# A change to a kernel

A Trainium2 kernel in raw Bass. Each change is traced through the code before it is run; then its result is given, and at the end why.

## The inputs

From the reference program:

~~~python
kernel_name = 'mk_adaln_d2_jaxref_r8_8c1278'
~~~

The reference program's inputs, by name, type and shape:

~~~text
L0_attn_x: float32 [8, 256, 128]
L0_attn_W_dkv: float32 [128, 32]
L0_attn_W_uk: float32 [32, 512]
L0_attn_W_uv: float32 [32, 512]
L0_attn_W_dq: float32 [128, 64]
L0_attn_W_uq: float32 [64, 512]
L0_attn_W_qr: float32 [64, 256]
L0_attn_W_kr: float32 [128, 32]
L0_attn_W_out: float32 [512, 128]
L0_attn_idx_wq: float32 [128, 256]
L0_attn_idx_wk: float32 [128, 64]
L0_attn_idx_w: float32 [4]
L0_attn_raw_delta: float32 [16]
L0_ffn_wqkv: float32 [2, 128, 1536]
L0_ffn_q_scale: float32 [2, 64]
L0_ffn_k_scale: float32 [2, 64]
L0_ffn_wo: float32 [2, 512, 128]
L0_ffn_ln_g: float32 [2, 128]
L0_ffn_ln_b: float32 [2, 128]
L0_ffn_w1: float32 [2, 128, 682]
L0_ffn_b1: float32 [2, 682]
L0_ffn_w2: float32 [2, 341, 128]
L0_ffn_b2: float32 [2, 128]
L0_c: float32 [8, 128]
L0_wmod: float32 [128, 768]
L1_attn_W_qkv: float32 [384, 128]
L1_attn_b_qkv: float32 [384]
L1_attn_W_out: float32 [128, 128]
L1_attn_b_out: float32 [128]
L1_ffn_gate_w: float32 [16, 128]
L1_ffn_expert_bias: float32 [16]
L1_ffn_w_gate: float32 [16, 128, 128]
L1_ffn_w_up: float32 [16, 128, 128]
L1_ffn_w_down: float32 [16, 128, 128]
L1_ffn_shared_gate_w: float32 [128, 128]
L1_ffn_shared_up_w: float32 [128, 128]
L1_ffn_shared_down_w: float32 [128, 128]
L1_c: float32 [8, 128]
L1_wmod: float32 [128, 768]
~~~

## The kernel

This version passes the check below. Parts that the changes do not touch are left out, as marked.

~~~python
import math
from contextlib import ExitStack
import numpy as np
import concourse.bass as bass
from concourse import mybir
F32 = mybir.dt.float32
BF16 = mybir.dt.bfloat16
U32 = mybir.dt.uint32
ALU = mybir.AluOpType
ACT = mybir.ActivationFunctionType
AX = mybir.AxisListType
P = 128
B, L, D = 8, 256, 128
NB = 2
PASSES = B // NB
NT = NB * L // P
W = NB * L
H, DH, DR, DC, DQ = 8, 64, 32, 32, 64
IH = 4
LW, RANKS = 64, 32
GT = L - LW
GP = 4
NG = GT // GP
GF = DC + 2 * DR
WIN = 64
HID = 341
SETUP = ("weights_loaded", "cols_set", "setup_exp", "c_act_ready", "delta_ready", "delta_sin", "mod_mm", "absorb_mm",
         "setup_done", "dve_setup_step", "act_setup_step")
ACROSS = ("x_loaded", "y_stored")
HC = [128, 128, 85]
E1, TOPK = 16, 8
H1, D1 = 16, 8
WMAX = 192
EXCLUDED, FORWARD, TAKEN = -3.0e38, -1.0e30, -3.4e38
MASKED = -1.0e30
SCALE_A = float(DH + DR) ** -0.5
SCALE_1 = 1.0 / math.sqrt(D1)
ROUTE = 2.826
WARM = (0, 0, 0, 0, 0)
LN_AND_EXP = "natural_log_exp_and_others"
LN_SHIFT = 65536.0
def shape_constants():
# ... lines 43 to 51 left out
    rank = np.arange(LW, LW + RANKS).astype(f)[None, :] * np.tile(theta, 2)[:, None]
# ... lines 53 to 82 left out
    c["pick"] = np.tile(np.eye(E1, dtype=f), (3, 1))
# ... lines 84 to 86 left out
    def __init__(self, eng, sem):
        self.eng, self.sem, self.n = eng, sem, 0
    def mark(self, ins):
        ins.then_inc(self.sem, 1)
        self.n += 1
        return self.n
    def wait(self, n=None):
        self.eng.wait_ge(self.sem, self.n if n is None else n)
    def link(self, ins):
        self.mark(ins)
        self.wait()
def program(nc, A, out, idx_scratch, score_scratch):
    ctx = ExitStack()
    with ctx:
        def sb(name, shape, dt=F32):
            return ctx.enter_context(nc.sbuf_tensor(name, shape, dt))
        done = ctx.enter_context(nc.semaphore("pass_done"))
        go = {n: ctx.enter_context(nc.semaphore("go_" + n)) for n in ("sp", "act", "dve", "pe")}
        sems = {}
        def sig(name):
            if name not in sems:
                sems[name] = ctx.enter_context(nc.semaphore(name))
            return sems[name]
        SAf = sb("SAf", [P, 4096])
        loads = []
        def weight(name, shape, src=None):
            t = sb("w_" + name, shape)
            loads.append((t[tuple(slice(None) for _ in shape)], A[name] if src is None else src))
            return t
# ... lines 116 to 127 left out
        w_q2 = weight("w_q2", [DQ, H * DC + H * DR])
# ... lines 129 to 157 left out
        gsc = region[:, parts[2]:parts[3]].rearrange("p (i n) -> p i n", i=3)
# ... lines 159 to 197 left out
        cqT = sb("cqT", [DQ, W])
# ... lines 199 to 205 left out
        kv_part = [sb(n, [P, NT, GF], BF16) for n in ("kv_hi", "kv_mid", "kv_lo")]
# ... lines 207 to 221 left out
        hot0 = kto[:, 0:3072].bitcast(BF16)
# ... lines 223 to 227 left out
        hot1 = big[:, 0:LW * RANKS // 2].bitcast(BF16)
# ... lines 229 to 240 left out
        PT = sb("PT", [P, 4, 512])
# ... lines 242 to 251 left out
        ps = ctx.enter_context(nc.psum_tensor("ps", [P, 8, 512], F32))
        def pass_end(eng, name):
            eng.drain().then_inc(done, 1)
            eng.wait_ge(go[name], 1)
            eng.sem_clear(go[name])
        def cols(k):
            return slice(P * k, P * k + P)
        def bcols(b):
            return slice(L * b, L * b + L)
        def keys(T):
            return P if T == 0 else WMAX
        def key_cols(b, T):
            return slice(L * b, L * b + P) if T == 0 else slice(L * b + LW, L * b + L)
        def SA(a, T, width):
            if a < 4 and a >= 2:
                first = GT * H + (a - 2) * H * (P + RANKS)
                flat = wide[:, first:first + H * width]
            else:
                flat = SAf[:, 2048 * T:2048 * T + H * width]
            return flat.rearrange("p (h n) -> p h n", h=H)
        def bc(ap, axis, n):
            v = ap.unsqueeze(axis)
            shape = list(v.shape)
            shape[axis] = n
            return v.broadcast_to(shape)
# ... lines 277 to 283 left out
        def probs1(u):
            return SAf[:, 1024 * (u % 4):1024 * (u % 4) + 1024].rearrange("p (e n) -> p e n", e=4)
        def turned_copy1(eng, u, which, done_):
            z = 2 * u + which
            eng.wait_ge(sig("l1_turned"), z + 1)
            if u >= 2:
                eng.wait_ge(sig("l1_pv"), u - 1)
            if which == 0:
                ins = eng.activation(PT[:, z % 4, :], ps[:, 4 + z % 3, :], ACT.Copy)
            else:
                ins = eng.tensor_copy(PT[:, z % 4, :], ps[:, 4 + z % 3, :])
            ins.then_inc(sig(done_), 1)
        def turn_bank(a, u):
            return (4, 5, 4, 4)[u] if a < 4 else (4, 5, 6, 4)[u]
        UNITS = {0: [(0, 0), (4, 0)], 1: [(0, 0), (0, 1), (4, 0), (4, 1)]}
        UNITS_BEFORE = [0, 2, 6, 8]
        block = ctx.enter_context(nc.Block())
        @block.sync
        def _(sp):
# ... lines 303 to 311 left out
            with sp.Fori(0, PASSES) as it:
# ... lines 313 to 325 left out
                def save_scores(b):
                    for n in range(3):
                        sp.wait_ge(sig("gsc_ready"), 3 * b + n + 1)
                        to = score_scratch[b, n, :].rearrange("(m q c) -> q m c", q=4, c=512)
                        sp.dma_start(to, gsc[:, n, :]).then_inc(sig("gsc_saved"), 16)
                def scores_back(b, T):
                    sp.wait_ge(sig("gsc_saved"), 48 * (b + 1))
                    sp.wait_ge(sig("hot_ready"), 2 * NB)
                    if b > 0:
                        sp.wait_ge(sig("gathT_mm"), 3 * NB)
                    for n in ([0] if T == 0 else [1, 2]):
                        p0 = LW if n == 0 else LW * (n - 1)
                        for t in range(GP):
                            own = score_scratch[b, n, :].rearrange("(t h g u r) -> t u g h r", t=GP, h=H, g=16, u=GP)
                            sp.dma_start(SA(2 * b + T, T, keys(T) + RANKS)[p0 + t:p0 + LW:GP, :, keys(T):], own[t, t])\
                              .then_inc(sig(f"gsc_back_{b}_{T}"), 16)
                def probs_out(b, T):
                    sp.wait_ge(sig("att_prob"), 2 * (2 * b + T + 1))
                    if b > 0:
                        sp.wait_ge(sig("xg_turned"), b)
                    for n in ([0] if T == 0 else [1, 2]):
                        p0 = LW if n == 0 else LW * (n - 1)
                        for t in range(GP):
                            sp.dma_start(xg[:, n, RANKS * t:RANKS * t + RANKS],
                                         SA(2 * b + T, T, keys(T) + RANKS)[p0 + t:p0 + LW:GP, :, keys(T):])\
                              .then_inc(sig(f"xg_loaded{T}"), 16)
# ... lines 352 to 370 left out
        def _(dve):
# ... lines 372 to 377 left out
            st.mark(dve.memset(kaT[:, :, :], 0.0))
            dve.wait_ge(sig("weights_loaded"), 16 * (len(loads) + len(rows)))
            dve.wait_ge(sig("setup_exp"), 3)
            st.link(dve.tensor_scalar(c_den[:, :, :], c_den[:, :, :], 1.0, None, ALU.add))
# ... lines 382 to 429 left out
            with dve.Fori(0, PASSES) as it:
                st = Steps(dve, sig("dve_step"))
                st.link(dve.tensor_copy(mod[:, :, :], modT[:, :, bass.ds(NB * it, NB)]))
                def layernorm(n, src, modulate, nout):
                    dve.wait_ge(sig("ln_mean"), n + 1)
                    dve.tensor_tensor(xc, src, ps[:, 0, :], ALU.subtract).then_inc(sig("ln_centered"), 1)
                    dve.wait_ge(sig("ln_centered"), n + 1)
                    dve.wait_ge(sig("ln_rstd"), n + 1)
                    st.link(dve.tensor_tensor(xc, xc, rstd, ALU.mult))
                    modulate()
                def by_batch(c, s, dst):
                    def go_():
                        for b in range(NB):
                            dve.tensor_scalar(dst[:, bcols(b)], xc[:, bcols(b)], mod[:, c, b:b + 1], mod[:, s, b:b + 1],
                                              ALU.mult, ALU.add).then_inc(sig("ln_out"), 1)
                    return go_
# ... lines 446 to 465 left out
                def tile_norm(a, T, width):
                    for half in range(2):
                        hs = slice(4 * half, 4 * half + 4)
                        dve.wait_ge(sig("att_exp"), 2 * a + half + 1)
                        st.link(dve.reciprocal(rl[:, a % 4, hs], ls[:, a % 4, hs]))
                        v = SA(a, T, width)[:, hs, :]
                        dve.tensor_tensor(v, v, bc(rl[:, a % 4, hs], 2, width), ALU.mult).then_inc(sig("att_prob"), 1)
                def tile_pt(a, T):
                    for u in range(len(UNITS[T])):
                        if u % 2:
                            dve.wait_ge(sig("pt_mm"), 12 * (a // 4) + UNITS_BEFORE[a % 4] + u + 1)
                            rows_ = P if UNITS[T][u][1] == 0 else LW
                            dve.tensor_copy(PT[0:rows_, u, :], ps[0:rows_, turn_bank(a, u), :]).then_inc(sig("pt_dve"), 1)
                dve.wait_ge(sig("xT_copied"), 1)
                layernorm(0, xT[:, :], by_batch(1, 0, hT), 2)
                dve.wait_ge(sig("kr_abs"), 1)
                kvp = ps[:, 6, 0:NT * (DC + DR)].rearrange("p (k n) -> p k n", k=NT)
                n = NT * (DC + DR)
                st.mark(dve.tensor_copy(kr_raw[:, :, :], kvp[:, :, DC:]))
                st.mark(dve.tensor_copy(kvsrc[:, :, 0:DC], kvp[:, :, 0:DC]))
# ... lines 486 to 520 left out
                for b in range(NB):
                    dve.wait_ge(sig(f"idx_spread{b}"), 16)
                    if b > 0:
                        dve.wait_ge(sig("gather_mm"), 12 * b)
                    else:
                        dve.wait_ge(sig("kv_split"), 5)
                    dve.tensor_scalar(hot0[:, :], idxb[b], source[:, 0:1], None, ALU.is_equal).then_inc(sig("hot_ready"), 1)
                    dve.tensor_scalar(hot1[:, :], idxb[b][:, 2 * LW * RANKS:], source[:, 1:2], None, ALU.is_equal)\
                       .then_inc(sig("hot_ready"), 1)
                    dve.wait_ge(sig("hot_ready"), 2 * b + 2)
                    if b > 0:
                        dve.wait_ge(sig("gscore_mm"), 3 * b)
                        dve.wait_ge(sig("gathT_mm"), 3 * b)
                    for g in range(12):
                        dve.wait_ge(sig("gather_mm"), 12 * b + g + 1)
                        dve.tensor_tensor(gath[:, 512 * g:512 * g + 512].rearrange("p (t r) -> p t r", r=RANKS),
                                          ps[0:GF, 2 + g % 2, :].rearrange("p (t r) -> p t r", r=RANKS),
                                          bc(rank_tab[:, :], 1, 16), ALU.mult).then_inc(sig("gath_evac"), 1)
                for a in range(2 * NB + 2):
                    b, T = a // 2, a % 2
                    if a < 2 * NB:
                        if T == 0:
                            st.link(dve.memset(SA(a, 0, P + RANKS)[0:LW, :, P:], MASKED))
                        tile_scores(a, T, keys(T) + RANKS, mask_a, None,
                                    (sig(f"gsc_back_{b}_{T}"), 64 * (1 + T)))
                    if a >= 2:
                        tile_pt(a - 2, T)
                    if 0 < a <= 2 * NB:
                        tile_norm(a - 1, 1 - T, keys(1 - T) + RANKS)
# ... lines 550 to 559 left out
                def shift(n):
                    v = fT[:, :].rearrange("p (b t) -> p b t", b=NB)
                    dve.tensor_copy(sh[0:64, :, :], v[0:64, :, :]).then_inc(sig("shifted"), 1)
                    dve.tensor_copy(sh[64:P, :, 1:L], v[64:P, :, 0:L - 1]).then_inc(sig("shifted"), 1)
                    dve.wait_ge(sig("shifted"), 2 * n + 2)
                for l in range(2):
                    shift(2 * l)
                    for k in range(NT):
                        T = k % 2
# ... lines 569 to 609 left out
                    def affine():
                        dve.tensor_scalar(hT[:, :], xc, ln_gb[:, l, 0:1], ln_gb[:, l, 1:2], ALU.mult, ALU.add)\
                           .then_inc(sig("ln_out"), 1)
# ... lines 613 to 693 left out
        def _(act):
            st = Steps(act, sig("act_setup_step"))
            act.wait_ge(sig("weights_loaded"), 16 * (len(loads) + len(rows)))
            act.wait_ge(sig("cols_set"), 4)
            act.activation(c_den[:, :, :], cT[:, :, :], ACT.Exp, scale=-1.0).then_inc(sig("setup_exp"), 1)
# ... lines 699 to 705 left out
            with act.Fori(0, PASSES) as it:
                st = Steps(act, sig("act_step"))
                act.preload_act_table_set(LN_AND_EXP)
                act.wait_ge(sig("x_turned"), 1)
                act.activation(xT[:, :], ps[:, 0, :], ACT.Copy).then_inc(sig("xT_copied"), 1)
                def layernorm(n):
                    act.wait_ge(sig("ln_centered"), n + 1)
                    act.activation(sq, xc, ACT.Square).then_inc(sig("ln_squared"), 1)
                    act.wait_ge(sig("ln_var"), n + 1)
                    st.link(act.activation(rstd, ps[:, 1, :], ACT.Ln, bias=eps_col[:, :]))
                    act.activation(rstd, rstd, ACT.Exp, scale=-0.5).then_inc(sig("ln_rstd"), 1)
                def tile_exp(a, T, width, scale):
                    for h in range(H):
                        if h % 4 == 0:
                            act.wait_ge(sig("att_bias"), 2 * a + h // 4 + 1)
                        v = SA(a, T, width)[:, h, :]
                        ins = act.activation(v, v, ACT.Exp, bias=nb[:, a % 4, h:h + 1],
                                             scale=SCALE_A if scale is None else scale[:, h:h + 1],
                                             accum_out=ls[:, a % 4, h:h + 1])
                        if h % 4 == 3:
                            ins.then_inc(sig("att_exp"), 1)
                def tile_pt(a, T):
                    for u in range(0, len(UNITS[T]), 2):
                        act.wait_ge(sig("pt_mm"), 12 * (a // 4) + UNITS_BEFORE[a % 4] + u + 1)
                        act.activation(PT[:, u, :], ps[:, turn_bank(a, u), :], ACT.Copy)\
                           .then_inc(sig("pt_act"), 1)
                def tile_out(a, dst):
                    act.wait_ge(sig("att_pv"), a + 1)
                    n = dst.shape[1]
                    act.activation(dst[:, :, cols(a % 4)], ps[:, 7, 0:n * P].rearrange("p (i n) -> p i n", i=n), ACT.Copy)\
                       .then_inc(sig("o_copied"), 1)
                layernorm(0)
                for i, (dst, bank) in enumerate(((kiT, 3), (qiT[:, 0, :], 4), (qiT[:, 1, :], 5))):
                    act.wait_ge(sig("a_proj"), i + 1)
                    act.activation(dst, ps[:, bank, :], ACT.Copy).then_inc(sig("a_copied"), 1)
                act.wait_ge(sig("a_proj"), 4)
                act.activation(cqT[:, :], ps[0:DQ, 2, :], ACT.Copy).then_inc(sig("a_copied"), 1)
                act.wait_ge(sig("kv_proj"), 1)
                kvp = ps[:, 6, 0:NT * (DC + DR)].rearrange("p (k n) -> p k n", k=NT)
                act.activation(kr_abs[:, :, :], kvp[:, :, DC:], ACT.Abs).then_inc(sig("kr_abs"), 1)
                act.wait_ge(sig("kr_abs"), 1)
# ... lines 747 to 755 left out
                act.wait_ge(sig("kaT_turned"), 1)
                def split_copy(i, src, n):
                    if n > 0:
                        act.wait_ge(sig("kv_split"), n)
                    act.activation(kv_part[i][:, :, :], src, ACT.Copy).then_inc(sig("kv_split"), 1)
                act.wait_ge(sig("kvsrc_ready"), 1)
                split_copy(0, kvsrc[:, :, :], 0)
                for s in range(2):
                    r = slice(DH * s, DH * s + DH)
                    act.activation(kaT[r, s, :], ps[r, 7, :], ACT.Copy).then_inc(sig("ka_copied"), 1)
                def query_parts(k):
                    q_abs, q_mu = q_tmp[k % 2][0:2]
                    raw = ps[:, 5 + k % 2, 0:H * DR]
                    act.wait_ge(sig("q2_mm"), k + 1)
                    if k >= 2:
                        act.wait_ge(sig("q_ready"), 3 * (k - 1))
                        act.wait_ge(sig("q_turned"), k - 1)
                    st.link(act.activation(q_abs, raw, ACT.Abs))
                    st.link(act.activation(q_abs, q_abs, ACT.Exp, scale=-1.0))
                    act.activation(q_mu, raw, ACT.Relu).then_inc(sig("q2_log"), 1)
                    act.activation(q_abs, q_abs, ACT.Ln, bias=one_col[:, :]).then_inc(sig("q2_log"), 1)
                    lat = ps[:, k % 2, 0:256].rearrange("p (h n) -> p h n", h=H)
                    act.activation(qa[k % 2][:, :, 0:DC], lat, ACT.Copy).then_inc(sig("q_latent"), 1)
                    act.activation(qb[k % 2][:, :, 0:DC], lat, ACT.Copy).then_inc(sig("q_latent"), 1)
                query_parts(0)
                split_copy(1, kv_rem[:, 0, :, :], 2)
                for k in range(NT):
                    if k == 0:
                        act.wait_ge(sig("y_stored"), 16)
                        act.sem_clear(sig("y_stored"))
                    if k + 1 < NT:
                        query_parts(k + 1)
                    if k == 1:
                        split_copy(2, kv_rem[:, 1, :, :], 4)
                    act.wait_ge(sig("q_turned"), k + 1)
                    act.activation(qaT[:, :, cols(k)], ps[:, 2, :].rearrange("p (i n) -> p i n", i=4), ACT.Copy)\
                       .then_inc(sig("qa_copied"), 1)
                    t0, t1, p0 = (0, LW, LW) if k % 2 == 0 else (LW, GT, 0)
                    for i in range(2):
                        src = ps[0:GF, 3 + i, :].rearrange("p (h t) -> p t h", h=4)[:, p0:P, :]
                        act.activation(qbT[:, k // 2, t0:t1, 4 * i:4 * i + 4], src, ACT.Copy).then_inc(sig("qb_copied"), 1)
                for b in range(NB):
                    if b > 0:
                        act.wait_ge(sig("gsc_saved"), 48 * b)
                    for n in range(3):
                        act.wait_ge(sig("gathT_mm"), 3 * b + n + 1)
                        act.activation(gathT[:, b, 16 * n:16 * n + 16, :],
                                       ps[:, (3 * b + n) % 2, :].rearrange("p (j c) -> p j c", c=DC), ACT.Copy)\
                           .then_inc(sig("gathT_ready"), 1)
                        act.wait_ge(sig("gscore_mm"), 3 * b + n + 1)
                        act.activation(gsc[:, n, :], ps[:, 5 + n, :], ACT.Copy).then_inc(sig("gsc_ready"), 1)
                def gathered(b):
                    act.wait_ge(sig("xg_turned"), b + 1)
                    act.wait_ge(sig("pdiag_zero"), 1)
                    for t in range(GP):
                        part = slice(RANKS * t, RANKS * t + RANKS)
                        act.activation(pdiag[part, :, t, :], ps[part, 2, 0:3 * P].rearrange("p (j h) -> p j h", h=H),
                                       ACT.Copy).then_inc(sig("pdiag_ready"), 1)
                    if b > 0:
                        act.wait_ge(sig("a_out"), 2 * b)
                    for n in range(3):
                        act.wait_ge(sig("og_mm"), 3 * b + n + 1)
                        act.activation(og[:, 64 * n:64 * n + 64, :],
                                       ps[0:DC, 3 - n % 2, :].rearrange("p (t h) -> p t h", h=H), ACT.Copy)\
                           .then_inc(sig("og_ready"), 1)
                for a in range(2 * NB + 2):
                    T = a % 2
# ... lines 823 to 826 left out
                    if 0 < a <= 2 * NB:
                        tile_pt(a - 1, 1 - T)
                    if a >= 3 and T == 1:
                        gathered((a - 3) // 2)
                layernorm(1)
                for l in range(2):
                    def values(b, c):
                        act.wait_ge(sig("v_mm"), 6 * l + 3 * b + c + 1)
                        r = LW if c == 2 else P
                        act.activation(vt[0:r, b, c, :], ps[0:r, 4 + c % 2, :], ACT.Copy).then_inc(sig("v_copied"), 1)
                    def squares(k):
                        m = NT * l + k
                        act.wait_ge(sig("qk_mm"), m + 1)
                        if k >= 2:
                            act.wait_ge(sig("ssq_ready"), m - 1)
                        act.activation(SAf[:, 1024 * (k % 2):1024 * (k % 2) + 1024]
                                       .rearrange("p (s n) -> p s n", s=2),
                                       ps[:, 2 * (k % 2):2 * (k % 2) + 2, :], ACT.Square).then_inc(sig("qk_squared"), 1)
                    squares(0)
                    for k in range(NT):
# ... lines 847 to 859 left out
                        qt = ps[:, 6, :].rearrange("p (i n) -> p i n", i=4)
                        act.activation(q_half[0:DH, :, 0, cols(k)], qt[0:DH], ACT.Copy).then_inc(sig("q_copied"), 1)
                        act.activation(q_half[DH:P, :, 1, cols(k)], qt[DH:P], ACT.Copy).then_inc(sig("q_copied"), 1)
                        act.activation(kT[:, :, cols(k)], ps[:, 7, :].rearrange("p (i n) -> p i n", i=4), ACT.Copy)\
                           .then_inc(sig("k_copied"), 1)
                    for k in range(NT):
# ... lines 866 to 903 left out
                act.wait_ge(sig("l1_recip_turned"), 1)
                act.activation(combT[:, :], ps[0:H1, 0, :], ACT.Copy).then_inc(sig("l1_recip_copied"), 1)
                act.wait_ge(sig("l1_recip_mm"), 1)
                act.activation(xc, ps[:, 1, :], ACT.Copy).then_inc(sig("l1_recip_wide"), 1)
                layernorm(5)
                act.wait_ge(sig("route_mm"), 1)
                act.activation(rt[:, 0, :], ps[:, 7, 0:NT * E1], ACT.Exp, scale=-1.0).then_inc(sig("route_exp"), 1)
                act.wait_ge(sig("comb_turned"), 1)
                act.activation(combS, ps[0:3 * E1, 7, :], ACT.Copy).then_inc(sig("comb_copied"), 1)
                for e in range(E1 + 1):
                    act.wait_ge(sig("e_gate"), e + 1)
# ... lines 915 to 917 left out
                act.wait_ge(sig("y_turned"), 1)
                act.activation(y_tok[:, :, :], ps[:, 7, :].rearrange("p (k n) -> p k n", k=NT), ACT.Copy).then_inc(sig("y_ready"), 1)
                pass_end(act, "act")
        @block.tensor
        def _(pe):
            mm = pe.matmul
            def keep_warm(bank, n):
                w = ident[:, :].bitcast(BF16)
                for _ in range(n):
                    mm(ps[:, bank, 0:2 * P], w[:, 0:P], w, start=True, stop=True)
            pe.wait_ge(sig("weights_loaded"), 16 * (len(loads) + len(rows)))
            for h in range(H):
                last = mm(ps[0:DQ, 1, DC * h:DC * h + DC], uqT[:, h, :], ukT[:, h, :], start=True, stop=True)
# ... lines 931 to 947 left out
            with pe.Fori(0, PASSES) as it:
# ... lines 949 to 953 left out
                def layernorm(n, src):
                    mm(ps[:, 0, :], mean_mat[:, :], src, start=True, stop=True).then_inc(sig("ln_mean"), 1)
                    keep_warm(1, WARM[0])
                    pe.wait_ge(sig("ln_squared"), n + 1)
                    mm(ps[:, 1, :], mean_mat[:, :], sq, start=True, stop=True).then_inc(sig("ln_var"), 1)
                    keep_warm(0, WARM[1])
                def tile_scores(a, T, queries_of, keys_of):
                    k, n = a % 4, keys(T)
                    for h in range(H):
                        last = mm(ps[:, h // 2, n * (h % 2):n * (h % 2) + n], queries_of(h, cols(k)),
                                  keys_of(h, key_cols(k // 2, T)), start=True, stop=True)
                        if h % 2:
                            last.then_inc(sig("att_mm"), 1)
                def tile_pt(a, T, width):
                    keep_warm(4, WARM[3])
                    for u, (h0, c) in enumerate(UNITS[T]):
                        first, n = (0, P) if c == 0 else (P, LW)
                        pe.wait_ge(sig("att_prob"), 2 * a + h0 // 4 + 1)
                        if u == 3 or (u == 2 and a < 4):
                            pe.wait_ge(sig("pt_act"), pt_act(a) + (2 if u == 3 and a < 4 else 1))
                        for i in range(4):
                            last = pe.transpose(ps[0:n, turn_bank(a, u), P * i:P * i + P],
                                                SA(a, T, width)[:, h0 + i, first:first + n], ident[:, :])
                        last.then_inc(sig("pt_mm"), 1)
                def pt_act(a):
                    return 6 * (a // 4) + UNITS_BEFORE[a % 4] // 2
# ... lines 980 to 998 left out
                for w, bank, r in ((w_ki[:, :], 3, P), (w_qi[:, 0:P], 4, P), (w_qi[:, P:], 5, P), (w_dq[:, :], 2, DQ)):
                    mm(ps[0:r, bank, :], w, hT[:, :], start=True, stop=True).then_inc(sig("a_proj"), 1)
                n = DC + DR
                for k in range(NT):
                    mm(ps[:, 6, n * k:n * k + n], hT[:, cols(k)], w_kv[:, :], start=True, stop=True)
                for b in range(NB):
                    mm(ps[:, 6, n * NT + DC * b:n * NT + DC * b + DC], hT[:, L * b + LW:L * b + LW + P], w_kv[:, 0:DC],
# ... lines 1006 to 1011 left out
                for k in range(NT):
# ... lines 1013 to 1016 left out
                    for h in (0, 2, 1, 3):
                        r = slice(DH * (h % 2), DH * (h % 2) + DH)
                        last = mm(ps[:, 2 + 2 * (k % 2) + h % 2, n * (h // 2):n * (h // 2) + n], qiT[r, h // 2, cols(k)],
                                  kiT[r, L * b:L * b + n], start=True, stop=True)
                    last.then_inc(sig("iscore_mm"), 1)
                pe.wait_ge(sig("ka_ready"), 2)
                for k in range(NT):
                    last = pe.transpose(ps[:, 7, cols(k)], ka[:, k, :, :].rearrange("p s n -> p (s n)"), ident[:, :])
                last.then_inc(sig("kaT_turned"), 1)
                pe.wait_ge(sig("irel"), 2 * NT)
                def queries_raw(k):
                    if k >= 2:
                        pe.wait_ge(sig("q2_log"), 2 * k - 2)
                        pe.wait_ge(sig("q_latent"), 2 * k - 2)
                    mm(ps[:, k % 2, 0:H * DC], cqT[:, cols(k)], w_q2[:, 0:H * DC], start=True, stop=True)
                    mm(ps[:, 5 + k % 2, 0:H * DR], cqT[:, cols(k)], w_q2[:, H * DC:], start=True, stop=True)\
                      .then_inc(sig("q2_mm"), 1)
                queries_raw(0)
                for k in range(NT):
                    if k + 1 < NT:
                        queries_raw(k + 1)
                    if k > 0:
                        pe.wait_ge(sig("qa_copied"), k)
                        pe.wait_ge(sig("qb_copied"), 2 * k)
                    keep_warm(2, WARM[4])
                    pe.wait_ge(sig("q_ready"), 3 * k + 3)
                    pe.wait_ge(sig("q_latent"), 2 * k + 2)
                    for i in range(4):
                        pe.transpose(ps[:, 2, P * i:P * i + P],
                                     qa[k % 2][:, 2 * i:2 * i + 2, :].rearrange("p h n -> p (h n)"), ident[:, :])
                    for h in range(H):
                        last = pe.transpose(ps[0:GF, 3 + h // 4, P * (h % 4):P * (h % 4) + P], qb[k % 2][:, h, :], ident[:, :])
                    last.then_inc(sig("q_turned"), 1)
                pe.wait_ge(sig("kv_split"), 5)
                pe.wait_ge(sig("qa_copied"), NT)
                pe.wait_ge(sig("qb_copied"), 2 * NT)
                for b in range(NB):
                    pe.wait_ge(sig("hot_ready"), 2 * b + 2)
                    for g in range(12):
                        if 12 * b + g >= 2:
                            pe.wait_ge(sig("gath_evac"), 12 * b + g - 1)
                        terms = [(kv_part[i][:, 2 * b, :], hot0[:, 512 * g:512 * g + 512]) for i in range(3)]
                        if g >= 8:
                            terms += [(kv_part[i][:, 2 * b + 1, :], hot1[:, 512 * (g - 8):512 * (g - 8) + 512])
                                      for i in range(3)]
                        for i, (l_, r_) in enumerate(terms):
                            last = mm(ps[0:GF, 2 + g % 2, :], l_, r_, start=(i == 0), stop=(i == len(terms) - 1))
                        last.then_inc(sig("gather_mm"), 1)
                    for n in range(3):
                        pe.wait_ge(sig("gath_evac"), 12 * b + 4 * n + 4)
                        if b > 0:
                            pe.wait_ge(sig("gsc_ready"), 3 * (b - 1) + n + 1)
                        for blk in range(4):
                            for q in range(4):
                                t = 64 * n + 16 * q + 4 * blk
                                last = mm(ps[32 * q:32 * q + 32, 5 + n, P * blk:P * blk + P],
                                          qbT[:, b, t:t + GP, :].rearrange("p t h -> p (t h)"),
                                          gath[:, RANKS * t:RANKS * t + P], start=True, stop=True)
                        last.then_inc(sig("gscore_mm"), 1)
                        if 3 * b + n >= 2:
                            pe.wait_ge(sig("gathT_ready"), 3 * b + n - 1)
                        for j in range(16):
                            c0 = P * (16 * n + j)
                            last = pe.transpose(ps[:, (3 * b + n) % 2, DC * j:DC * j + DC], gath[0:DC, c0:c0 + P], ident[0:DC, 0:DC])
                        last.then_inc(sig("gathT_mm"), 1)
                pe.wait_ge(sig("gathT_ready"), 6)
                pe.wait_ge(sig("ka_copied"), 2)
                def gathered(b):
                    for T in range(2):
                        pe.wait_ge(sig(f"xg_loaded{T}"), 64 * (1 + T) * (b + 1))
                    pe.wait_ge(sig("att_evac"), 4 * min(2 * b + 4, 2 * NB))
                    if b > 0:
                        pe.wait_ge(sig("og_ready"), 3 * b)
                    for n in range(3):
                        last = pe.transpose(ps[:, 2, P * n:P * n + P], xg[:, n, :], ident[:, :])
                    last.then_inc(sig("xg_turned"), 1)
                    pe.wait_ge(sig("pdiag_ready"), 4 * b + 4)
                    for n in range(3):
                        if n == 2:
                            pe.wait_ge(sig("og_ready"), 3 * b + 1)
                        for j in range(16 * n, 16 * n + 16):
                            c0 = RANKS * (j - 16 * n)
                            last = mm(ps[0:DC, 3 - n % 2, c0:c0 + GP * H], gathT[:, b, j, :],
                                      pdiag[:, j, :, :].rearrange("p t h -> p (t h)"), start=True, stop=True)
                        last.then_inc(sig("og_mm"), 1)
                    pe.wait_ge(sig("o_copied"), 2 * b + 2)
                    pe.wait_ge(sig("og_ready"), 3 * b + 3)
                    if b > 0:
                        pe.wait_ge(sig("x_updated"), b)
                    for i in range(2):
                        last = mm(ps[:, 6, 0:L], w_vo4[:, i, :], oTa[:, i, bcols(b)], start=(i == 0), stop=(i == 1))
                    last.then_inc(sig("a_out"), 1)
                    for h in range(H):
                        last = mm(ps[:, 6, L:L + GT], w_vo[:, h, :], og[:, :, h], start=(h == 0), stop=(h == H - 1))
                    last.then_inc(sig("a_out"), 1)
                for a in range(2 * NB + 2):
                    T = a % 2
# ... lines 1114 to 1121 left out
                    if 0 < a <= 2 * NB:
# ... lines 1123 to 1125 left out
                        tile_pt(a - 1, 1 - T, keys(1 - T) + RANKS)
                    if a >= 3 and T == 1:
                        gathered((a - 3) // 2)
                pe.wait_ge(sig("x_updated"), 2)
                layernorm(1, xT[:, :])
                for l in range(2):
                    pe.wait_ge(sig("shifted"), 4 * l + 2)
                    def values(b, c):
                        n = 6 * l + 3 * b + c
                        if n > 0:
                            pe.wait_ge(sig("v_copied"), n)
                        first, m = ((0, P), (LW, P), (L - LW, LW))[c]
                        mm(ps[0:m, 4 + c % 2, :], sh[:, b, first:first + m], wqkv[:, l, 1024:], start=True, stop=True)\
                          .then_inc(sig("v_mm"), 1)
                    def queries_keys(k):
                        m = NT * l + k
                        if k >= 2:
                            pe.wait_ge(sig("qk_ready"), m - 1)
                            pe.wait_ge(sig("qk_squared"), m - 1)
                        x = sh[:, k // 2, P * (k % 2):P * (k % 2) + P]
                        bank = 2 * (k % 2)
                        mm(ps[:, bank, :], x, wqkv[:, l, 0:512], start=True, stop=True)
                        mm(ps[:, bank + 1, :], x, wqkv[:, l, 512:1024], start=True, stop=True).then_inc(sig("qk_mm"), 1)
# ... lines 1149 to 1170 left out
                    def values0(a, T):
                        b = (a % 4) // 2
                        tile_pv(a, T, DH, lambda h, c: vt[0:(P if c == 0 else LW), b, T + c, DH * h:DH * h + DH])
# ... lines 1174 to 1211 left out
                def scores1(u):
                    k = u // 4
                    pe.wait_ge(sig("q_own"), u + 1)
                    if u >= 2:
                        pe.wait_ge(sig("l1_exp"), u - 1)
                    for e in range(4):
                        last = mm(ps[:, 2 * (u % 2) + e // 2, L * (e % 2):L * (e % 2) + L], q_own[:, u % 4, e, :],
                                  k1T[:, bcols(k // 2)], start=True, stop=True)
                    last.then_inc(sig("l1_mm"), 1)
                def turn1(u):
                    pe.wait_ge(sig("l1_exp"), u + 1)
                    for z in (2 * u, 2 * u + 1):
                        if z >= 3:
                            pe.wait_ge(sig("l1_pt_act" if (z - 3) % 2 == 0 else "l1_pt_dve"), (z - 3) // 2 + 1)
                        for i in range(4):
                            e, c = 2 * (z % 2) + i // 2, i % 2
                            last = pe.transpose(ps[:, 4 + z % 3, P * i:P * i + P], probs1(u)[:, e, P * c:P * c + P], ident[:, :])
                        last.then_inc(sig("l1_turned"), 1)
                def values1(u):
                    k, g = u // 4, u % 4
                    pe.wait_ge(sig("l1_pt_act"), u + 1)
                    pe.wait_ge(sig("l1_pt_dve"), u + 1)
                    for c in range(2):
                        for e in range(4):
                            z, i = 2 * u + e // 2, 2 * (e % 2) + c
                            last = mm(ps[32 * e:32 * e + 32, 7, cols(k)], v_own[:, 2 * (k // 2) + c, e, g, :],
                                      PT[:, z % 4, P * i:P * i + P], start=(g == 0 and c == 0), stop=(g == 3 and c == 1))
                    last.then_inc(sig("l1_pv"), 1)
# ... lines 1240 to 1262 left out
                def expert_in(e):
                    s = e % 2
                    if e >= 2:
                        pe.wait_ge(sig("e_silu"), e - 1)
                    mm(ps[:, s, :], experts[:, 0, e, :], hT[:, :], start=True, stop=True).then_inc(sig("e_gate"), 1)
                    if e >= 2:
                        pe.wait_ge(sig("e_hidden"), e - 1)
                    mm(ps[:, 2 + s, :], experts[:, 1, e, :], hT[:, :], start=True, stop=True).then_inc(sig("e_up"), 1)
                def expert_weight(e):
                    if e < E1:
                        mm(ps[:, 4 + e % 2, :], bc(pick_bf[:, e], 1, P), combS, start=True, stop=True)\
                          .then_inc(sig("e_comb"), 1)
# ... lines 1275 to 1292 left out
                for k in range(NT):
                    last = pe.transpose(ps[:, 7, cols(k)], xT[:, cols(k)], ident[:, :])
                last.then_inc(sig("y_turned"), 1)
                pass_end(pe, "pe")
        @block.gpsimd
        def _(pool):
            pool.wait_ge(sig("setup_done"), 1)
            with pool.Fori(0, PASSES) as it:
                st = Steps(pool, sig("pool_step"))
                pool.memset(pdiag[:, :, :, :], 0.0).then_inc(sig("pdiag_zero"), 1)
                hi, mid, lo = kv_part
                pool.wait_ge(sig("kv_split"), 1)
                pool.tensor_tensor(kv_rem[:, 0, :, :], kvsrc[:, :, :], hi[:, :, :], ALU.subtract).then_inc(sig("kv_split"), 1)
                v8 = lambda ap: ap.rearrange("p (h n) -> p h n", h=H)
                for k in range(NT):
                    T = k % 2
                    q_abs, q_mu, q_c, q_s = q_tmp[k % 2]
                    pool.wait_ge(sig("q2_log"), 2 * k + 2)
                    st.link(pool.tensor_tensor(q_mu, q_mu, q_abs, ALU.add))
                    if k >= 2:
                        pool.wait_ge(sig("q_turned"), k - 1)
                    qa_, qb_ = qa[k % 2], qb[k % 2]
                    for s, dsts in ((0, (qa_[:, :, DC:],)), (1, (qb_[:, :, DC:2 * DC], qb_[:, :, 2 * DC:]))):
                        C, Sn = ropeC[:, 2 * s + T, :], ropeS[:, 2 * s + T, :]
                        st.mark(pool.tensor_tensor(v8(q_c), v8(q_mu), bc(C, 1, H), ALU.mult))
                        st.mark(pool.tensor_tensor(v8(q_s)[:, :, 0:16], v8(q_mu)[:, :, 16:32], bc(Sn[:, 0:16], 1, H), ALU.mult))
                        st.link(pool.tensor_tensor(v8(q_s)[:, :, 16:32], v8(q_mu)[:, :, 0:16], bc(Sn[:, 16:32], 1, H), ALU.mult))
                        for dst in dsts:
                            pool.tensor_tensor(dst, v8(q_c), v8(q_s), ALU.add).then_inc(sig("q_ready"), 1)
                        pool.wait_ge(sig("q_ready"), 3 * k + (1, 3)[s])
                    if k == 0:
                        pool.wait_ge(sig("kv_split"), 3)
                        pool.tensor_tensor(kv_rem[:, 1, :, :], kv_rem[:, 0, :, :], mid[:, :, :], ALU.subtract)\
                            .then_inc(sig("kv_split"), 1)
                pool.wait_ge(sig("a_out"), 2 * NB)
                pool.memset(q_half[DH:P, :, 0, :], 0.0).then_inc(sig("q_zero"), 1)
                pool.memset(q_half[0:DH, :, 1, :], 0.0).then_inc(sig("q_zero"), 1)
                pool.wait_ge(sig("f_done"), 2)
                pool.memset(v_own[:, :, :, :, :], 0.0).then_inc(sig("v_zero"), 1)
                pool.wait_ge(sig("q1_copied"), 1)
                for u in range(4 * NT):
                    k, g = u // 4, u % 4
                    if u >= 4:
                        pool.wait_ge(sig("l1_mm"), u - 3)
                    pool.tensor_tensor(q_own[:, u % 4, :, :], bc(q1T[:, cols(k)], 1, 4),
                                       bc(own_head[:, g::4], 2, P), ALU.mult).then_inc(sig("q_own"), 1)
                pool.drain().then_inc(done, 1)
                pool.wait_ge(done, 5)
                pool.sem_clear(done)
                for name in sorted(sems):
                    if name not in SETUP + ACROSS:
                        pool.sem_clear(sems[name])
                for name in sorted(go):
                    pool.sem_inc(go[name], 1)
def lay_out(a):
    f = np.float32
    n = {k: np.asarray(v) for k, v in a.items()}
    o = dict(shape_constants())
    o["x"] = np.concatenate([n["L0_attn_x"], np.zeros((NB, L, D), f)], 0)
    o["cT"] = np.stack([n["L0_c"].T, n["L1_c"].T], 1)
    o["wmod"] = np.stack([n["L0_wmod"], n["L1_wmod"]], 1)
    o["w_kv"] = np.concatenate([n["L0_attn_W_dkv"], n["L0_attn_W_kr"]], 1)
    o["w_ki"] = np.concatenate([n["L0_attn_idx_wk"]] * 2, 1)
    o["w_qi"] = n["L0_attn_idx_wq"]
    o["w_dq"] = n["L0_attn_W_dq"]
    o["uqT"] = n["L0_attn_W_uq"].reshape(DQ, H, DH).transpose(2, 1, 0)
    o["ukT"] = n["L0_attn_W_uk"].reshape(DC, H, DH).transpose(2, 1, 0)
    o["uvT"] = n["L0_attn_W_uv"].reshape(DC, H, DH).transpose(2, 1, 0)
    o["w_out0"] = n["L0_attn_W_out"].reshape(H, DH, D).transpose(1, 0, 2)
    o["w_q2"] = np.concatenate([n["L0_attn_W_qr"], n["L0_attn_W_qr"]], 1)
    o["idx_w"] = n["L0_attn_idx_w"].reshape(1, IH)
    o["raw_delta"] = n["L0_attn_raw_delta"].reshape(1, DR // 2)
    o["delta_col"] = np.tile(n["L0_attn_raw_delta"], GF // (DR // 2)).reshape(GF, 1)
    qs, ks = n["L0_ffn_q_scale"], n["L0_ffn_k_scale"]
    roll = lambda s: np.roll(s, DH // 2, 1)
    o["qk_scale"] = np.concatenate([qs, ks, roll(qs), roll(ks)], 1).reshape(1, 2 * 4 * DH)
    o["wqkv"] = n["L0_ffn_wqkv"].transpose(1, 0, 2)
    o["wo"] = n["L0_ffn_wo"].reshape(2, 4, P, D).transpose(2, 0, 1, 3)
    o["ln_gb"] = np.stack([n["L0_ffn_ln_g"], n["L0_ffn_ln_b"]], 1).transpose(2, 0, 1)
    o["w1"] = n["L0_ffn_w1"].transpose(1, 0, 2)
    pad = np.zeros((2, 2, 3 * P), f)
    pad[:, :, :HID] = n["L0_ffn_b1"].reshape(2, 2, HID)
    o["b1"] = pad.reshape(2, 2, 3, P).transpose(3, 0, 1, 2)
    pad = np.zeros((2, 3 * P, D), f)
    pad[:, :HID] = n["L0_ffn_w2"]
    o["w2"] = pad.reshape(2, 3, P, D).transpose(2, 0, 1, 3)
    o["b2"] = n["L0_ffn_b2"].T
    w = n["L1_attn_W_qkv"].reshape(H1, 3, D1, D)
    bias = n["L1_attn_b_qkv"].reshape(H1, 3, D1)
    for i, name in ((0, "q"), (1, "k")):
        o["w1" + name] = w[:, i].reshape(D, D).T
        o["b1" + name] = bias[:, i].reshape(D, 1)
    o["w1v"] = w[:, 2].reshape(D, D).T
    o["b1v"] = bias[:, 2].reshape(D, 1)
    o["w1o"] = n["L1_attn_W_out"].T
    o["b1o"] = n["L1_attn_b_out"].reshape(D, 1)
    o["gate_w"] = n["L1_ffn_gate_w"].T
    o["e_bias"] = n["L1_ffn_expert_bias"].reshape(1, E1)
    both = [np.concatenate([n["L1_ffn_w_" + name], n[f"L1_ffn_shared_{name}_w"][None]], 0)
            for name in ("gate", "up", "down")]
    o["experts"] = np.stack(both, 0).transpose(3, 0, 1, 2)
    return {k: np.ascontiguousarray(v) for k, v in o.items()}
def kernel(**inputs):
# ... lines 1396 to 1399 left out
    A = {k: nc.dram_tensor("in_" + k, v.shape, mybir.dt.from_np(v.dtype), kind="ExternalInput").ap()
         for k, v in arrays.items()}
    out = nc.dram_tensor("out_x", (B, L, D), F32, kind="ExternalOutput").ap()
    idx = nc.dram_tensor("idx_scratch", (NB, GT * RANKS), BF16, kind="Internal").ap()
    scores = nc.dram_tensor("score_scratch", (NB, 3, P * 512), F32, kind="Internal").ap()
# ... lines 1405 to 1408 left out
~~~

## The check

Each version is built for the chip and then run in the instruction-level simulator with its race detector on. The run must end, and the outputs must be finite and agree with the reference within bounds. A version can fail by a data race, a semaphore race, a deadlock, NaN or inf, wrong values, a read of memory that it has not written, or a refusal by the build. The simulator fills memory that was never written with NaN and refuses most reads of bytes that still belong to an earlier tile.

## Change 1, to the kernel above

~~~diff
--- before.py
+++ after.py
@@ -534,7 +534,7 @@
                     for g in range(12):
                         dve.wait_ge(sig("gather_mm"), 12 * b + g + 1)
                         dve.tensor_tensor(gath[:, 512 * g:512 * g + 512].rearrange("p (t r) -> p t r", r=RANKS),
-                                          ps[0:GF, 2 + g % 2, :].rearrange("p (t r) -> p t r", r=RANKS),
+                                          ps[0:GF, 5 + g % 2, :].rearrange("p (t r) -> p t r", r=RANKS),
                                           bc(rank_tab[:, :], 1, 16), ALU.mult).then_inc(sig("gath_evac"), 1)
                 for a in range(2 * NB + 2):
                     b, T = a // 2, a % 2
@@ -765,7 +765,7 @@
                     act.activation(kaT[r, s, :], ps[r, 7, :], ACT.Copy).then_inc(sig("ka_copied"), 1)
                 def query_parts(k):
                     q_abs, q_mu = q_tmp[k % 2][0:2]
-                    raw = ps[:, 5 + k % 2, 0:H * DR]
+                    raw = ps[:, k % 2, H * DC:]
                     act.wait_ge(sig("q2_mm"), k + 1)
                     if k >= 2:
                         act.wait_ge(sig("q_ready"), 3 * (k - 1))
@@ -1028,11 +1028,27 @@
                     if k >= 2:
                         pe.wait_ge(sig("q2_log"), 2 * k - 2)
                         pe.wait_ge(sig("q_latent"), 2 * k - 2)
-                    mm(ps[:, k % 2, 0:H * DC], cqT[:, cols(k)], w_q2[:, 0:H * DC], start=True, stop=True)
-                    mm(ps[:, 5 + k % 2, 0:H * DR], cqT[:, cols(k)], w_q2[:, H * DC:], start=True, stop=True)\
-                      .then_inc(sig("q2_mm"), 1)
+                    mm(ps[:, k % 2, :], cqT[:, cols(k)], w_q2[:, :], start=True, stop=True).then_inc(sig("q2_mm"), 1)
+                def gather(b):
+                    pe.wait_ge(sig("hot_ready"), 2 * b + 2)
+                    for g in range(12):
+                        if 12 * b + g >= 2:
+                            pe.wait_ge(sig("gath_evac"), 12 * b + g - 1)
+                        if b > 0 and g == 0:
+                            pe.wait_ge(sig("gsc_ready"), 3 * b)
+                        terms = [(kv_part[i][:, 2 * b, :], hot0[:, 512 * g:512 * g + 512]) for i in range(3)]
+                        if g >= 8:
+                            terms += [(kv_part[i][:, 2 * b + 1, :], hot1[:, 512 * (g - 8):512 * (g - 8) + 512])
+                                      for i in range(3)]
+                        for i, (l_, r_) in enumerate(terms):
+                            last = mm(ps[0:GF, 5 + g % 2, :], l_, r_, start=(i == 0), stop=(i == len(terms) - 1))
+                        last.then_inc(sig("gather_mm"), 1)
                 queries_raw(0)
                 for k in range(NT):
+                    if k == NT - 1:
+                        pe.wait_ge(sig("kv_split"), 5)
+                        pe.wait_ge(sig("ka_copied"), 2)
+                        gather(0)
                     if k + 1 < NT:
                         queries_raw(k + 1)
                     if k > 0:
@@ -1047,21 +1063,11 @@
                     for h in range(H):
                         last = pe.transpose(ps[0:GF, 3 + h // 4, P * (h % 4):P * (h % 4) + P], qb[k % 2][:, h, :], ident[:, :])
                     last.then_inc(sig("q_turned"), 1)
-                pe.wait_ge(sig("kv_split"), 5)
                 pe.wait_ge(sig("qa_copied"), NT)
                 pe.wait_ge(sig("qb_copied"), 2 * NT)
                 for b in range(NB):
-                    pe.wait_ge(sig("hot_ready"), 2 * b + 2)
-                    for g in range(12):
-                        if 12 * b + g >= 2:
-                            pe.wait_ge(sig("gath_evac"), 12 * b + g - 1)
-                        terms = [(kv_part[i][:, 2 * b, :], hot0[:, 512 * g:512 * g + 512]) for i in range(3)]
-                        if g >= 8:
-                            terms += [(kv_part[i][:, 2 * b + 1, :], hot1[:, 512 * (g - 8):512 * (g - 8) + 512])
-                                      for i in range(3)]
-                        for i, (l_, r_) in enumerate(terms):
-                            last = mm(ps[0:GF, 2 + g % 2, :], l_, r_, start=(i == 0), stop=(i == len(terms) - 1))
-                        last.then_inc(sig("gather_mm"), 1)
+                    if b > 0:
+                        gather(b)
                     for n in range(3):
                         pe.wait_ge(sig("gath_evac"), 12 * b + 4 * n + 4)
                         if b > 0:
@@ -1339,9 +1345,12 @@
                 pool.drain().then_inc(done, 1)
                 pool.wait_ge(done, 5)
                 pool.sem_clear(done)
-                for name in sorted(sems):
-                    if name not in SETUP + ACROSS:
-                        pool.sem_clear(sems[name])
+                numbers = sorted(sems[name].num for name in sems if name not in SETUP + ACROSS)
+                first = 0
+                for i, number in enumerate(numbers):
+                    if i + 1 == len(numbers) or numbers[i + 1] != number + 1:
+                        pool.sem_clear(range(numbers[first], number + 1))
+                        first = i + 1
                 for name in sorted(go):
                     pool.sem_inc(go[name], 1)
 def lay_out(a):
~~~

### Trace

1. The diff, hunk by hunk.
- DVE evacuation: the source of `gath` moves from banks 2/3 to banks 5/6 (`5 + g % 2`), partitions 0:96.
- ACT `query_parts`: `raw` moves from bank 5/6 columns 0:256 to bank `k % 2`, columns 256:512.
- PE `queries_raw`: two matmuls become one 512-column matmul into bank `k % 2`. A new `gather(b)` writes banks 5/6, with a `gsc_ready` wait when b > 0 and g == 0.
- PE query loop: `gather(0)` now runs at k == 3, after waits on `kv_split` 5 and `ka_copied` 2.
- PE batch loop: the inline gather goes, along with its `kv_split` wait (moved) and `hot_ready` and `gath_evac` waits (now in `gather`). `gather(1)` is called at b == 1.
- Pool: the per-name `sem_clear` becomes clears over ranges of semaphore numbers.

2. The merged matmul. `w_q2` is [64, 256 + 256], so the output is 512 fp32 columns, 2048 bytes, exactly one bank. The Trainium skill's PSUM page allows one matmul output up to one bank. The latent half is columns 0:256 (`lat`) and the rope half is 256:512 (`raw`), matching the weight order. Operand widths are legal.

3. Reuse of banks 0/1 by the queries. `queries_raw(2)` overwrites bank 0 after `q2_log` >= 2 and `q_latent` >= 2. `query_parts(0)` reads `raw` in Abs (linked) and in Relu (first `q2_log` increment), then `lat` in two copies (`q_latent` 1 and 2). Both counts therefore cover all readers. For k = 3 the values are 4 and 4, which cover `query_parts(1)`. While PE writes bank 1 for k = 1, ACT reads only bank 0. Closed by the two waits.

4. Who last used banks 0/1 before `gathT`? `query_parts(3)` reads bank 1. PE waits `q_ready` 12, which Pool reaches only after `q2_log` 8, and `q_latent` 8. `gathT` n = 0 and n = 1 come later, so they are ordered behind those reads.

5. Can `gather(0)` at k == 3 deadlock? `kv_split` goes 1 (ACT), 2 (Pool), 3 (ACT `split_copy(1)`), 4 (Pool after its k = 0), 5 (ACT at k = 1 after `query_parts(2)`). The last needs `q2_mm` 3, issued by PE at k = 1. It also needs `q_ready` 3 and `q_turned` 1, both produced before k == 3. `ka_copied` 2 is incremented by ACT before `query_parts(0)`. `hot_ready` 2 comes from DVE after `idx_spread0` and `kv_split` 5. The DVE selection lines and the SP lines before it are left out. Nothing printed makes DVE wait for `q_turned` 4. No cycle appears in the printed lines.

6. Are banks 5/6 free when `gather(0)` starts? Bank 5 held index projections and index scores; PE has passed `irel` 2 * NT. Bank 6 held `kvp`; its copies feed `kvsrc_ready`, which precedes `kv_split` 1, and `kr_abs` is read before that. The old rope half no longer lives there. `gather(0)` matches start flags on each group: `start=(i == 0)`, up to six matmuls. Entry is clean on the printed lines.

7. Inside `gather(0)`: group g goes to bank 5 + g % 2. g = 0 and 1 need no evacuation wait. g = 2 waits `gath_evac` 1 (group 0 read from bank 5). g = 7 waits 6 (group 5 read from bank 6). g = 11 waits 10, so groups 0 to 9 are known to be read. Internally the alternation is correct. On leaving the function, group 10 in bank 5 (evacuation count 11) and group 11 in bank 6 (count 12) are not known to be read.

8. What writes banks 5/6 next? The score matmuls, unchanged: `mm(ps[32 * q:32 * q + 32, 5 + n, ...` with `pe.wait_ge(sig("gath_evac"), 12 * b + 4 * n + 4)`. For b = 0, n = 0 the wait is for 4, already met, and the target is bank 5. Does anything else bring `gath_evac` 11 before that write? Between the two PE waits on `q_ready` 12, `q_latent` 8, `qa_copied` 4 and `qb_copied` 8. `q_ready` comes from Pool, which depends on `q2_log` and `q_turned`. The copies come from ACT after `q_turned` 4. None of these chains passes through DVE's evacuation of group 10. So DVE's read `ps[0:GF, 5 + g % 2, :]` at g = 10 and PE's score write to bank 5 are unordered. They share partitions 0:96. In practice the query transposes give DVE time here, but nothing states the order.

9. n = 1 in the same trip: the wait is for 8, the write is to bank 6, and group 11 needs 12. Waits in between are `gsc_ready`-free for b = 0, and `gathT_ready` is asked only when 3b + n >= 2. So this write is unordered as well. n = 2 waits 12 and writes bank 7, too late to help.

10. b = 1 is tighter. `gather(1)` waits `hot_ready` 4 and, at g = 0, `gsc_ready` 3, so ACT's reads of banks 5, 6 and 7 from b = 0 are complete; its entry is ordered. Its last wait is `gath_evac` 22. The score loop follows directly with `gath_evac` 16 and `gsc_ready` 1, both already met, and writes bank 5. Only the six matmuls of group 11 stand between. Group 10's read completes at count 23. The same gap holds for bank 6: n = 1 waits 20, group 11 completes at 24.

11. Does PE's queue order cover this? The Trainium skill's tensor engine page says matmuls complete in program order, which orders PE with itself only. DVE's read is on another engine. The PSUM page states that two engines on the same bank and quadrant at once raise a collision and need a semaphore guard by bank, and gather partitions 0:96 share three quadrants with the scores. In the old layout gather used banks 2/3 and scores 5 to 7, so for the score matmuls themselves the weaker counts 4, 8, 12 only had to protect `gath`; the move makes 4 and 8 insufficient.

12. `gath` reads and early write. The scores read `gath` columns up to 2048 for n = 0, which count 4 covers. `gath` is now written while the k = 3 query work is still running; the lines placing `gath` are left out, so aliasing with the query buffers cannot be judged.

13. The range clears. `numbers` is sorted; a run ends where the next number is not `number + 1`, and `first` advances to i + 1. Each run clears exactly the listed numbers, and excluded names break a run. `go` and `done` are not in `sems`. The clears still follow `done` 5. Whether `sem_clear` takes a range is a matter of the builder, not of the printed lines.

14. Weighing. The query merge, the moved waits and the clears hold on the printed lines. The fault that decides is in steps 8 to 10: score matmuls into banks 5 and 6 that nothing orders after DVE's reads of gather groups 10 and 11, first met in the first pass at b = 0, n = 0. It is missing on every schedule as an ordering, even where timing would happen to spare the data. With the race detector on, a data race on PSUM is the forecast.

Verdict before the run: it fails with a data race (chance of passing: 6 in 100).

### Result

The version failed with a data race.

~~~text
PsumBankConflict: PSUM bank conflict (core 0): PE WRITE(ps) and the earlier DVE READ(ps) both use PSUM bank 5, partitions 0-31, and nothing orders them: the earlier instruction is DVE instruction #179 and engine PE is only synchronized with DVE instructions through #178.
Prior Instruction I-548 : DVE TensorTensor wait:S[gather_mm]>=11 out=[dt.float32@wide_set+5120:[[6144, 96], [1, 512]]] in=[dt.float32@ps_set+2560:[[4096, 96], [1, 512]], dt.float32@rank_tab_set:[[32, 96], [0, 16], [1, 32]]] op=AluOpType.mult  update:S[gath_evac]++1
Current Instruction I-2402 :  PE Matmult wait:S[gath_evac]>=4 out=[dt.float32@ps_set+2560:[[4096, 32], [1, 128]]] in=[dt.float32@wide_set:[[6144, 96], [1, 128]], dt.float32@queries_set+2048:[[5120, 96], [1, 32]]] start_tensor_calc=True stop_tensor_calc=True tile_size=(128, 32) tile_position=(0, 0) 
~~~

## Trying a fix

Steps 8 to 10 found it. PE's matmul I-2402 writes bank 5 after `gath_evac` >= 4, while DVE's I-548, the group 10 evacuation behind `gather_mm` >= 11, may still be reading it. Bank 5 needs count `12 * b + 11`; bank 6 needs `12 * b + 12`.

~~~diff
--- before.py
+++ after.py
@@ -1070,5 +1070,5 @@
                         gather(b)
                     for n in range(3):
-                        pe.wait_ge(sig("gath_evac"), 12 * b + 4 * n + 4)
+                        pe.wait_ge(sig("gath_evac"), 12 * b + (11, 12, 12)[n])
                         if b > 0:
                             pe.wait_ge(sig("gsc_ready"), 3 * (b - 1) + n + 1)
~~~

For both batches the score writes now follow the last evacuation of their bank, and the larger counts still cover every `gath` column read. PE has issued all twelve groups before waiting, so DVE can reach counts 11 and 12 without a cycle. Entry to `gather(1)` already waits for `gsc_ready` 3. The remaining risks are the range clears at pass end, which the failed run had not reached, and left-out users of the moved banks. Chance of passing: 88 in 100.

The patched version passed the check.

The run confirms that counts 11 and 12 order both score banks behind DVE's reads, with no deadlock; the patched version was not run on a chip. The patch cures the fault and keeps the change whole. It holds the n = 0 scores, and what PE runs after them, until group 10 is evacuated, and the n = 1 scores until group 11 is; the n = 0 scores may still overlap the evacuation of group 11. A wait for `12 * b + 12` at the end of `gather(b)` would also order both banks; it was not run. The range clears passed too, though no run tested them alone.

## Why change 1 failed

The deciding rule comes from the message and the Trainium skill's PSUM page: two engines on one bank and quadrant need a semaphore between them. Before the change the gather and score banks were disjoint, so for the score matmuls themselves the score wait had only `gath` to protect. By that page a chip would raise `PSUM_COLLISION` and return wrong data if the accesses overlap, and an early score write would corrupt `gath`; not run.

The trace in hindsight. The forecast was right, and step 8 decided it; step 7 had counted groups 0 to 9 as covered.

Steps 9 and 10 named further cases (bank 6 at n = 1, and both banks at b = 1); the message reports only the case of step 8. The patched version orders them all with the one changed wait. Steps 5, 6 and 12 rested partly on left-out lines. The patched version keeps the early `gather(0)` and the range `sem_clear` and passes, which settles the deadlock, aliasing and builder doubts for the simulator only.

To carry over. When a producer's PSUM banks are moved onto banks that a later matmul writes, recount whether that matmul's wait, or an earlier wait on its engine, covers the last reader of each bank, not only the SBUF data that the wait was written to protect.
